# A change to a kernel

A Trainium2 kernel in raw Bass. Each change is traced through the code before it is run; then its result is given, and at the end why.

## The inputs

From the reference program:

~~~python
kernel_name = 'mk_adaln_d2_jaxref_r8_4572e6'
~~~

The reference program's inputs, by name, type and shape:

~~~text
L0_attn_x: float32 [2, 1024, 128]
L0_attn_W_r: float32 [128, 128]
L0_attn_b_r: float32 [128]
L0_attn_W_k: float32 [128, 128]
L0_attn_b_k: float32 [128]
L0_attn_W_v: float32 [128, 128]
L0_attn_b_v: float32 [128]
L0_attn_W_td: float32 [128, 128]
L0_attn_b_td: float32 [128]
L0_attn_global_decay: float32 [128]
L0_ffn_wqkv: float32 [2, 128, 1536]
L0_ffn_q_scale: float32 [2, 64]
L0_ffn_k_scale: float32 [2, 64]
L0_ffn_wo: float32 [2, 512, 128]
L0_ffn_ln_g: float32 [2, 128]
L0_ffn_ln_b: float32 [2, 128]
L0_ffn_w1: float32 [2, 128, 682]
L0_ffn_b1: float32 [2, 682]
L0_ffn_w2: float32 [2, 341, 128]
L0_ffn_b2: float32 [2, 128]
L0_c: float32 [2, 128]
L0_wmod: float32 [128, 768]
L1_attn_nu_log: float32 [64]
L1_attn_theta_log: float32 [64]
L1_attn_gamma_log: float32 [64]
L1_attn_B_re: float32 [64, 128]
L1_attn_B_im: float32 [64, 128]
L1_attn_C_re: float32 [128, 64]
L1_attn_C_im: float32 [128, 64]
L1_attn_D: float32 [128, 128]
L1_ffn_router_w: float32 [8, 128]
L1_ffn_router_bias: float32 [8]
L1_ffn_sw1: float32 [128, 256]
L1_ffn_sw3: float32 [128, 256]
L1_ffn_sw2: float32 [256, 128]
L1_ffn_ew1: float32 [8, 128, 128]
L1_ffn_ew2: float32 [8, 128, 128]
L1_c: float32 [2, 128]
L1_wmod: float32 [128, 768]
~~~

## The kernel

This version passes the check below. Parts that the changes do not touch are left out, as marked.

~~~python
from contextlib import ExitStack
import numpy as np
import concourse.bass as bass
from concourse import mybir
F32 = mybir.dt.float32
BF16 = mybir.dt.bfloat16
I32 = mybir.dt.int32
ALU = mybir.AluOpType
ACT = mybir.ActivationFunctionType
AX = mybir.AxisListType
P = 128
B, T = 2, 1024
NTOK = B * T
NT = NTOK // P
GW = 512
NG = NTOK // GW
GPB = NG // B
TPG = GW // P
LAYERS = 2
H, DH = 8, 64
W = 64
INNER = H * DH
HID = 341
HCH = [(0, 128), (128, 128), (256, 85)]
NE = 8
SEQ = 16
NCH = T // SEQ
PASSES = 4
EPS = 1e-5
TWO_PI = 6.283185
V_BR, V_BK, V_BV, V_BTD, V_GD = range(5)
V_LNG, V_LNB, V_B2 = 5, 7, 9
V_B1 = 11
V_C = 23
V_NU, V_TH, V_GAM, V_SGN = 27, 28, 29, 30
NV = 31
SA, CA, GA, SB, CB, GB = range(6)
class Steps:
    def __init__(self, eng, sem):
        self.eng, self.sem, self.base, self.n = eng, sem, 0, 0
    def did(self, ins):
        ins.then_inc(self.sem, 1)
        self.n += 1
    def sync(self):
        self.eng.wait_ge(self.sem, self.base + self.n)
    def one(self, ins):
        self.did(ins)
        self.sync()
    def enter(self, i, per):
        self.start, self.per = self.base + self.n, per
        self.base, self.n = self.start + i * per, 0
    def leave(self, times):
        assert self.n == self.per, (self.n, self.per)
        self.base, self.n = self.start + times * self.per, 0
def program(nc, a, out):
    with ExitStack() as ctx:
        def sb(name, shape, dt=F32):
            return ctx.enter_context(nc.sbuf_tensor(name, shape, dt))
        def ps(name, shape):
            return ctx.enter_context(nc.psum_tensor(name, shape, F32))
        def sem(name):
            return ctx.enter_context(nc.semaphore(name))
# ... lines 63 to 78 left out
        before = sb("before", [P, NE, NE])
        ropeb = sb("ropeb", [P, NT // B, 4, DH])
        qks = sb("qks", [P, 2, 2, DH])
        rope = sb("rope", [P, NT, 4, DH])
        half = sb("half", [P, 16])
        mod = sb("mod", [P, 2, 6, 2])
# ... lines 85 to 88 left out
        zero = sb("zero", [P, 1])
        zeros = sb("zeros", [P, P])
        zeros2 = sb("zeros2", [P, 4])
        x_cm = sb("x_cm", [P, NTOK])
# ... lines 93 to 122 left out
        pT = sb("pT", [P, H, P])
        vAB = sb("vAB", [P, 2, 2, H * (DH + 1)])
        vA, vB = (vAB[:, k, :, :].rearrange("p u (h d) -> p u h d", h=H) for k in range(2))
        ph = vAB[:, :, :, :].rearrange("p k u n -> p (k u n)")[:, 0:B * (T + 1)].rearrange("p (b t) -> p b t", b=B)
        orc = sb("orc", [P, H])
# ... lines 128 to 134 left out
        cnti = sb("cnti", [1, 8], I32)
        cntf = sb("cntf", [1, 8])
        psQK = ps("psQK", [P, 2, GW])
        psS = ps("psS", [P, 2, GW])
        psO = ps("psO", [P, 2, GW])
        psT0 = ps("psT0", [P, GW])
        psT1 = ps("psT1", [P, GW])
        names = """ld_x ld_ew ld_c ld_wr ld_wa ld_wq ld_wl ld_lru ld_moe ld_out st_out
            init silu_c mod_mm mod_fin mod_sc
            ln_t1 ln_var ln_rstd ln_norm ln_t2 ln_out
            xT_fill xT_evac
            kv_mm ek_ready gek_ready ekv_ready sb_ready den_ready r_mm r_ready rcp_ready quot_ready cur_ready x_mixed
            dve dve_b act_own pool_own fallback fallback_b rope_ready tabs_phase tabs_ready z_ready hsA_ready
            staged qk_mm sq_done ssq_done rope_ab rope_c rn_ready q_ready k_ready
            v_fill v_evac qT_fill qT_evac kT_fill kT_evac pT_fill pT_evac oT_fill oT_evac
            s_done negmax p_ready pv_done va_up va_low o_norm
            wo_done zmid hsM_ready g_mm a_mm gelu_done hg_done w2_done
            bu_mm bu_half lru_g lru_m1 lru_m2 lru_a y_done xmid_ready
            rt_mm sig_done pairs_ready better_ready comb_ready sh_mm sh_act sh_h ey_done eh_mm eh_act ey_used acc_done
            gb_mm gb_ready fx_t out_ready""".split()
        s = {n: sem(n) for n in names}
        block = ctx.enter_context(nc.Block())
        def gsl(g):
            return slice(g * GW, (g + 1) * GW)
        def bof(g):
            return g // GPB
        def ln_no(stage, g):
            return stage * NG + g
        def stat_bank(n):
            if n >= 4 * NG:
                bank = psS[:, 1, :] if late_kind(n) else psT0[:, :]
            elif n in (2 * NG, 3 * NG):
                bank = psQK[:, 1, :]
            else:
                bank = psS[:, 0, :] if n // NG == 1 and n % 2 else psT0[:, :]
            return bank.rearrange("p (n d) -> p n d", n=TPG)
        def stat_flat(n):
            return stat_bank(n).rearrange("p n d -> p (n d)")
        def w2_bank(l, g):
            return psT0[:, :] if g >= NG - 2 and l + 1 < LAYERS else psQK[:, 1, :]
        def out_bank(n):
            return psO[:, 1, :] if n >= 4 * NG and late_kind(n) else psT1[:, :]
        late_order = [(0, 0), (0, 1)]
        for g in range(NG + 1):
            late_order += [(k, h) for k, h in ((1, g - 1), (0, g + 2)) if 0 <= h < NG and (k or h > 1)]
        def late_ln(kind, g):
            return 4 * NG + late_order.index((kind, g))
        def late_kind(n):
            return late_order[n - 4 * NG][0] if n < 6 * NG - 1 else 0
        def bank_before(n):
            if n < 4 * NG + 2:
                return n
            return max([k + 1 for k in range(4 * NG, n) if late_kind(k) == late_kind(n)], default=4 * NG)
        def passed(l, i):
            return l * (NT - 1) + i + 1
        def tile(i):
            return slice(i * P, (i + 1) * P) if isinstance(i, int) else bass.ds(i * P, P)
        def some(count):
            return not (isinstance(count, int) and count <= 0)
        UNR = 3
        sg = sq[:, 0:P].rearrange("p (n e) -> p n e", n=NT)
        sel = sq[:, P:2 * P].rearrange("p (n e) -> p n e", n=NT)
        comb = sq[:, 2 * P:3 * P].rearrange("p (n e) -> p n e", n=NT)
        den = sq[:, 3 * P:3 * P + NT]
        big4 = ra[:, :].rearrange("p (n e j) -> p n e j", n=NT, e=NE)
        big5 = rb[:, :].rearrange("p (n e j) -> p n e j", n=NT, e=NE)
        sh4 = [P, NT, NE, NE]
        @block.sync
        def _(sp):
            xr = a["x"].rearrange("b t d -> (b t) d").rearrange("(n p) d -> p n d", p=P)
            for g in range(NG):
                sp.dma_start(xt[:, g * TPG:(g + 1) * TPG, :], xr[:, g * TPG:(g + 1) * TPG, :]).then_inc(s["ld_x"], 16)
            sp.dma_start(wrkv[:, :, :], a["wrkv"]).then_inc(s["ld_wr"], 16)
            sp.dma_start(tvec, a["tvec"].to_broadcast([P, T])).then_inc(s["ld_lru"], 16)
            sp.dma_start(wlru[:, :, :], a["wlru"]).then_inc(s["ld_lru"], 16)
            sp.dma_start(identb[:, :], a["identb"]).then_inc(s["ld_wa"], 16)
            sp.dma_start(ropeb[:, :, :, :], a["rope"]).then_inc(s["ld_wa"], 16)
            sp.dma_start(masks[:, :, :], a["masks"]).then_inc(s["ld_wa"], 16)
            sp.dma_start(qks[:, :, :, :], a["qks"].to_broadcast([P, 2, 2, DH])).then_inc(s["ld_wa"], 16)
            for l in range(LAYERS):
                if l:
                    sp.wait_ge(s["v_fill"], NT * l)
                sp.dma_start(wqkv[:, :], a["wqkv"][l]).then_inc(s["ld_wq"], 16)
                if l:
                    sp.wait_ge(s["z_ready"], NG * l)
                sp.dma_start(wo[:, :, :], a["wo"][l].rearrange("(c p) n -> p c n", p=P)).then_inc(s["ld_wl"], 16)
                sp.dma_start(w1[:, :], a["w1"][l]).then_inc(s["ld_wl"], 16)
                sp.dma_start(w2[:, 0:2, :], a["w2"][l, 0:256, :].rearrange("(c p) n -> p c n", p=P)).then_inc(s["ld_wl"], 16)
                sp.dma_start(w2[0:HID - 256, 2, :], a["w2"][l, 256:HID, :]).then_inc(s["ld_wl"], 16)
                if l == 0:
                    for dst, name in ((wsh[:, :, :], "wsh"), (wsh2[:, :, :], "wsh2"), (wrt[:, :], "wrt"),
                                      (before[:, :, :], "before")):
                        sp.dma_start(dst, a[name]).then_inc(s["ld_moe"], 16)
                    sp.dma_start(rbias[:, :], a["rbias"].to_broadcast([P, NE])).then_inc(s["ld_moe"], 16)
                    sp.wait_ge(s["x_mixed"], NG)
                    sp.dma_start(ew1, a["ew1"]).then_inc(s["ld_ew"], 16)
                    sp.dma_start(ew2, a["ew2"]).then_inc(s["ld_ew"], 16)
            outr = out.rearrange("b t d -> (b t) d").rearrange("(n p) d -> p n d", p=P)
            for g in range(NG):
                sp.wait_ge(s["out_ready"], TPG * (g + 1))
                sp.dma_start(outr[:, g * TPG:(g + 1) * TPG, :], big[:, 4, gsl(g)].rearrange("p (n d) -> p n d", n=TPG)).then_inc(s["st_out"], 16)
            sp.wait_ge(s["st_out"], 16 * NG)
        @block.scalar
        def _(act):
            act.dma_start(ident[:, :], a["ident"]).then_inc(s["ld_c"], 16)
            act.dma_start(vec[:, :], a["vec"]).then_inc(s["ld_c"], 16)
            act.dma_start(wmod[:, :, :], a["wmod"]).then_inc(s["ld_c"], 16)
            own = Steps(act, s["act_own"])
            act.wait_ge(s["ld_c"], 48)
            act.activation(silc[:, :], vec[:, V_C:V_C + 4], ACT.Silu).then_inc(s["silu_c"], 1)
            def ln_norm(n, src=None):
                act.wait_ge(s["ln_rstd"], n + 1)
                if n >= 2:
                    act.wait_ge(s["ln_t2"], n - 1)
                src = stat_bank(n) if src is None else src
                for k in range(TPG):
                    act.activation(lnx[:, n % 2, k, :], src[:, k, :], ACT.Identity, bias=nmr[:, n % 2, k:k + 1],
                                   scale=rst[:, n % 2, k:k + 1]).then_inc(s["ln_norm"], 1)
            def ln_out(n, dst, scale, bias):
                act.wait_ge(s["ln_t2"], n + 1)
                act.activation(dst, out_bank(n), ACT.Identity, bias=bias, scale=scale).then_inc(s["ln_out"], 1)
            def mixer_norm(g):
                ln_norm(ln_no(0, g), xt[:, g * TPG:(g + 1) * TPG, :])
            def mixer_out(g):
                act.wait_ge(s["xT_fill"], g + 1)
                act.activation(x_cm[:, gsl(g)], psT0[:, :], ACT.Copy).then_inc(s["xT_evac"], 1)
                if g == 0:
                    act.wait_ge(s["mod_sc"], 1)
                b = bof(g)
                ln_out(ln_no(0, g), hsA[:, gsl(g)], mod[:, 0, CA, b:b + 1], mod[:, 0, SA, b:b + 1])
# ... lines 265 to 277 left out
            for g in range(NG):
                act.wait_ge(s["r_mm"], g + 1)
                own.one(act.activation(rsg[:, gsl(g)], psQK[:, g % 2, :], ACT.Sigmoid, bias=vec[:, V_BR:V_BR + 1]))
                act.activation(rsg[:, gsl(g)], rsg[:, gsl(g)], ACT.Copy, scale=20.0).then_inc(s["r_ready"], 1)
            def squares(n, part):
                act.wait_ge(s["qk_mm"], 2 * n + part + 1)
                if some(n):
                    act.wait_ge(s["ssq_done"], 2 * n - 1 + part)
                act.activation(sq[:, part * INNER:(part + 1) * INNER], psQK[:, part, :], ACT.Square).then_inc(s["sq_done"], 1)
            def stack_out(g):
                b = bof(g)
                ln_out(ln_no(1, g), z[:, gsl(g)], mod[:, 0, CB, b:b + 1], mod[:, 0, SB, b:b + 1])
            act.wait_ge(s["tabs_phase"], 1)
            act.activation(tcos, tcos, ACT.Sin, scale=TWO_PI).then_inc(s["tabs_ready"], 1)
            act.activation(tsin[:, :], tsin[:, :], ACT.Sin, scale=sc[:, 8:9]).then_inc(s["tabs_ready"], 1)
            ln_norm(ln_no(1, 0))
            for g in range(NG):
                stack_out(g)
                if g + 1 < NG:
                    ln_norm(ln_no(1, g + 1))
                if g == 1:
                    squares(0, 0)
                    squares(0, 1)
            def four(bank):
                return bank[:, :].rearrange("p (c t) -> p c t", c=4)
            def v_copy(l, i, u):
                n = l * NT + i
                act.wait_ge(s["v_fill"], n + 1)
                src = psT1[:, :].rearrange("p (h d) -> p h d", h=H)
                if some(i - 1):
                    act.wait_ge(s["va_up"], passed(l, i - 2))
                act.activation(vB[:, u, :, 0:DH], src, ACT.Copy).then_inc(s["v_evac"], 1)
            def v_low(n, u):
                act.wait_ge(s["v_evac"], n + 1)
                act.activation(vA[0:64, u, :, 0:DH], vB[0:64, u, :, 0:DH], ACT.Copy).then_inc(s["va_low"], 1)
            def qk_copy(n, u):
                act.wait_ge(s["qT_fill"], n + 1)
                qd = qTp[:, :, :].rearrange("p (c e) t -> p c e t", e=2)
                for e in range(2):
                    r = slice(64 * e, 64 * e + 64)
                    act.activation(qd[r, :, e, :], four(psT0)[r], ACT.Copy).then_inc(s["qT_evac"], 1)
                act.wait_ge(s["kT_fill"], n + 1)
                act.activation(kT2[:, :, u::2, :], psT1[:, :].rearrange("p (c w t) -> p c w t", c=4, w=2),
                               ACT.Copy).then_inc(s["kT_evac"], 1)
            def exps(n, hb):
                act.wait_ge(s["negmax"], 2 * n + hb + 1)
                for h in range(4 * hb, 4 * hb + 4):
                    act.activation(prob[:, h, :], psS[:, hb, (h % 4) * P:(h % 4 + 1) * P], ACT.Exp,
                                   bias=nmx[:, h:h + 1]).then_inc(s["p_ready"], 1)
            def attn_body(l, i, u, left=2):
                n = l * NT + i
                exps(n, 1)
                act.wait_ge(s["pT_fill"], 2 * n + 1)
                act.activation(pT[:, 0:4, :], four(psT1), ACT.Copy).then_inc(s["pT_evac"], 1)
                if left > 1:
                    squares(n + 2, 0)
                act.wait_ge(s["pT_fill"], 2 * n + 2)
                act.activation(pT[:, 4:8, :], four(psT0), ACT.Copy).then_inc(s["pT_evac"], 1)
                if left > 1:
                    squares(n + 2, 1)
                if left:
                    v_copy(l, i + 1, 1 - u)
                    qk_copy(n + 1, 1 - u)
                    v_low(n + 1, 1 - u)
                    exps(n + 1, 0)
                if left == 0:
                    ln_norm(ln_no(2 + l, 0))
                act.wait_ge(s["oT_fill"], n + 1)
                act.activation(oT[:, :, tile(i)], four(psT0), ACT.Copy).then_inc(s["oT_evac"], 1)
            def mlp_ln_out(l, g):
                ln_out(ln_no(2 + l, g), hn[:, g % 2, :], vec[:, V_LNG + l:V_LNG + l + 1], vec[:, V_LNB + l:V_LNB + l + 1])
            def mlp_gelus(l, g):
                for j, (o, m) in enumerate(HCH):
                    if j == 1 and g + 1 < NG:
                        ln_norm(ln_no(2 + l, g + 1))
                    elif j == 1 and l + 1 == LAYERS:
                        ln_norm(late_ln(0, 0))
                    k = (l * NG + g) * 3 + j
                    act.wait_ge(s["g_mm"], k + 1)
                    if k >= 2:
                        act.wait_ge(s["hg_done"], k - 1)
                    c = V_B1 + 6 * l + 3 + j
                    act.activation(gel[0:m, k % 2, :], psS[0:m, k % 2, :], ACT.Gelu, bias=vec[0:m, c:c + 1]).then_inc(s["gelu_done"], 1)
            for l in range(LAYERS):
                n = l * NT
                v_copy(l, 0, 0)
                squares(n + 1, 0)
                squares(n + 1, 1)
                qk_copy(n, 0)
                v_low(n, 0)
                exps(n, 0)
                attn_body(l, 0, 0)
                attn_body(l, 1, 1)
                with act.Fori(1, NT // 2 - 1) as r:
                    attn_body(l, 2 * r, 0)
                    attn_body(l, 2 * r + 1, 1)
                attn_body(l, NT - 2, 0, 1)
                attn_body(l, NT - 1, 1, 0)
                mlp_ln_out(l, 0)
                for g in range(NG):
                    if g == NG - 1 and l + 1 < LAYERS:
                        squares((l + 1) * NT, 0)
                        squares((l + 1) * NT, 1)
                    mlp_gelus(l, g)
                    if g + 1 < NG:
                        mlp_ln_out(l, g + 1)
            def lru_out(g):
                b = bof(g)
                ln_out(late_ln(0, g), hn[:, g % 2, :], mod[:, 1, CA, b:b + 1], mod[:, 1, SA, b:b + 1])
            def expert_out(g):
                b = bof(g)
                ln_out(late_ln(1, g), hsA[:, gsl(g)], mod[:, 1, CB, b:b + 1], mod[:, 1, SB, b:b + 1])
            def shared_silu(k):
                act.wait_ge(s["sh_mm"], 2 * k + 1)
                if k >= 2:
                    act.wait_ge(s["sh_h"], k - 1)
                act.activation(gel[:, k % 2, :], psS[:, k % 2, :], ACT.Silu).then_inc(s["sh_act"], 1)
# ... lines 395 to 423 left out
        def _(pool):
            own = Steps(pool, s["pool_own"])
            pool.memset(zeros[:, :], 0.0).then_inc(s["init"], 1)
            pool.memset(half[:, :], -0.5).then_inc(s["init"], 1)
            pool.memset(kT2[:, :, :, :], 0.0).then_inc(s["init"], 1)
            pool.memset(qTp[:, :, :], 0.0).then_inc(s["init"], 1)
            pool.wait_ge(s["init"], 4)
            def copy(dst, src):
                return pool.tensor_scalar(dst, src, 1.0, 0.0, ALU.mult, ALU.add)
            def alone(k):
                pool.tensor_tensor(zeros2[:, k:k + 1], zeros[:, 0:1], zeros[:, 1:2], ALU.add)
            def ln_rstd(n):
                pool.wait_ge(s["ln_var"], n + 1)
                if n >= 2:
                    pool.wait_ge(s["ln_norm"], TPG * (n - 1))
                own.one(pool.tensor_tensor(rst[:, n % 2, :], mv[:, n % 2, :, 1], half[:, 0:TPG], ALU.pow))
                pool.tensor_tensor(nmr[:, n % 2, :], nmean[:, n % 2, :], rst[:, n % 2, :], ALU.mult).then_inc(s["ln_rstd"], 1)
            def rope_tables(l):
                for b in range(B):
                    for c in range(4):
# ... lines 444 to 446 left out
                        if c % 2 == 0:
                            i = pool.tensor_tensor(dst, src, scl.unsqueeze(1).to_broadcast([P, 8, DH]), ALU.mult)
                        else:
                            r = scl.rearrange("p (a d) -> p a d", a=2)[:, ::-1, :]
                            i = pool.tensor_tensor(dst.rearrange("p n (a d) -> p n a d", a=2),
                                                   src.rearrange("p n (a d) -> p n a d", a=2),
                                                   r.unsqueeze(1).to_broadcast([P, 8, 2, DH // 2]), ALU.mult)
                        i.then_inc(s["rope_ready"], 1)
            pool.wait_ge(s["ld_c"], 48)
# ... lines 456 to 471 left out
            def quotient(g):
                c = gsl(g)
                pool.wait_ge(s["rcp_ready"], g + 1)
                pool.tensor_tensor(ekv[:, c], ekv[:, c], gek[:, c], ALU.mult).then_inc(s["quot_ready"], 1)
            def current(g):
                c = gsl(g)
                pool.wait_ge(s["quot_ready"], g + 1)
                pool.wait_ge(s["r_ready"], g + 1)
                pool.tensor_tensor(ekv[:, c], ekv[:, c], rsg[:, c], ALU.mult).then_inc(s["cur_ready"], 1)
# ... lines 481 to 496 left out
            CH = float(np.round(C1 * 4096 * 4) / (4096 * 4))
            CL = C1 - CH
            MAGIC = 1.5 * 2 ** 23
            th = sc[:, 5:6]
            def ts(dst, src, s1, s2, o0, o1):
                own.one(pool.tensor_scalar(dst, src, s1, s2, o0, o1))
            def tt(dst, x0, x1, op):
                own.one(pool.tensor_tensor(dst, x0, x1, op))
# ... lines 505 to 532 left out
            def stage(l, i, u):
                n = l * NT + i
                if some(i - 1):
                    pool.wait_ge(s["v_fill"], n - 1)
                alone(u)
                pool.tensor_tensor(hst[:, u, :], hsA[:, tile(i)], zeros[:, :], ALU.add).then_inc(s["staged"], 1)
            for g in range(NG):
                ln_rstd(ln_no(1, g))
# ... lines 541 to 544 left out
            pool.wait_ge(s["x_mixed"], NG)
            pool.memset(vAB[:, :, :, :].rearrange("p k u (h d) -> p (k u h) d", h=H)[:, :, DH:], 1.0).then_inc(s["init"], 1)
            pool.wait_ge(s["init"], 5)
            def heads(x, part):
                return x[:, part * INNER:(part + 1) * INNER].rearrange("p (h d) -> p h d", h=H)
            def rope_sum(n, part):
                r = slice(part * INNER, (part + 1) * INNER)
                pool.wait_ge(s["rope_ab"], 4 * n + 2 * part + 2)
                pool.tensor_tensor(ra[:, r], ra[:, r], rb[:, r], ALU.add).then_inc(s["rope_c"], 1)
            def k_normed(n):
                pool.wait_ge(s["rope_c"], 2 * n + 2)
                pool.wait_ge(s["rn_ready"], n + 1)
                if some(n):
                    pool.wait_ge(s["kT_fill"], n)
                pool.tensor_tensor(heads(qkn, 1), heads(ra, 1), nw[:, 0, 8:16].unsqueeze(2).to_broadcast([P, H, DH]),
                                   ALU.mult).then_inc(s["k_ready"], 1)
            def pool_body(l, i, u, left=2):
                n = l * NT + i
                if left > 1:
                    stage(l, i + 2, u)
                if left:
                    rope_sum(n + 1, 0)
                    pool.wait_ge(s["rope_c"], 2 * n + 3)
                    pool.wait_ge(s["v_evac"], n + 1)
                    if some(n):
                        pool.wait_ge(s["pv_done"], n)
                    pool.tensor_tensor(vA[64:128, 1 - u, :, 0:DH], vB[64:128, u, :, 0:DH],
                                       zeros[64:128, 0:1].unsqueeze(2).to_broadcast([64, H, DH]), ALU.add).then_inc(s["va_up"], 1)
                    pool.wait_ge(s["va_up"], passed(l, i))
                    rope_sum(n + 1, 1)
                    k_normed(n + 1)
            for l in range(LAYERS):
                n = l * NT
                if l:
                    pool.wait_ge(s["hsA_ready"], 2 * NG * l + 2)
                    stage(l, 0, 0)
                    stage(l, 1, 1)
                for part in range(2):
                    rope_sum(n, part)
                k_normed(n)
                pool.wait_ge(s["hsA_ready"], 2 * NG * (l + 1))
                pool_body(l, 0, 0)
                pool_body(l, 1, 1)
                with pool.Fori(1, NT // 2 - 1) as r:
# ... lines 589 to 612 left out
            pool.wait_ge(s["pairs_ready"], 2)
            own.one(pool.tensor_tensor(big4, big4, before[:, :, :].unsqueeze(1).to_broadcast(sh4), ALU.mult))
            pool.tensor_tensor(big4, big4, big5, ALU.add).then_inc(s["better_ready"], 1)
        @block.vector
        def _(dve):
            own = Steps(dve, s["dve"])
            def ln_stats(n, src):
                if n >= 2:
                    dve.wait_ge(s["ln_norm"], TPG * (n - 1))
                for k in range(TPG):
                    own.did(dve.bn_stats(st6[:, k, :], src[:, k, :]))
                own.sync()
                for k in range(TPG):
                    own.did(dve.bn_aggr(mv[:, n % 2, k, :], st6[:, k, :]))
                own.sync()
                own.did(dve.tensor_scalar(nmean[:, n % 2, :], mv[:, n % 2, :, 0], -1.0, None, ALU.mult))
                dve.tensor_scalar(mv[:, n % 2, :, 1], mv[:, n % 2, :, 1], EPS, None, ALU.add).then_inc(s["ln_var"], 1)
# ... lines 630 to 635 left out
            def modulation(k):
                dve.wait_ge(s["mod_mm"], k + 1)
                own.one(dve.tensor_copy(mod[:, k, :, :], psQK[:, k, 0:12].rearrange("p (k n) -> p k n", k=6)))
                own.did(dve.tensor_scalar(mod[:, k, CA::3, :], mod[:, k, CA::3, :], 1.0, None, ALU.add))
                gk = mod[:, k, GA::3, :]
                sgn, mag = modt[:, 0, :, :], modt[:, 1, :, :]
                own.did(dve.tensor_scalar(sgn, gk, 0.0, 2.0, ALU.is_ge, ALU.mult))
                own.one(dve.scalar_tensor_tensor(out=mag, in0=gk, scalar=-1.0, in1=gk, op0=ALU.mult, op1=ALU.max))
                own.one(dve.tensor_scalar(sgn, sgn, -1.0, None, ALU.add))
                own.one(dve.scalar_tensor_tensor(out=gk, in0=mag, scalar=0.25, in1=sgn, op0=ALU.max, op1=ALU.mult))
                dve.tensor_copy(zero[:, 0:1], mod[:, k, 0, 0:1]).then_inc(s["mod_fin"], 1)
            modulation(0)
            def ln(n):
                dve.wait_ge(s["ln_t1"], n - NG + 1)
                ln_stats(n, stat_bank(n))
            for g in range(2, NG):
                ln_stats(ln_no(0, g), xt[:, g * TPG:(g + 1) * TPG, :])
            for g in range(NG):
# ... lines 654 to 658 left out
                dve.wait_ge(s["ekv_ready"], g + 1)
                td = sc[:, 0:1].to_broadcast([P, GW])
                last = g * GW - 1
                first = g % GPB == 0
# ... lines 663 to 674 left out
            def at(j):
                return ph[:, :, j:j + SEQ * (NCH - 1) + 1:SEQ]
            both = [own, Steps(dve, s["dve_b"])]
            both[1].did(dve.memset(vst[:, 1, :], 0.0))
            def membrane_pass(steps):
                for j in range(SEQ):
                    for b in range(B):
                        steps[b].sync()
                        steps[b].did(dve.scalar_tensor_tensor(out=vst[:, b, :], in0=at(j)[:, b, :], scalar=-0.3,
                                                              in1=cur[:, b, :, j], op0=ALU.mult, op1=ALU.add))
                    for b in range(B):
                        steps[b].sync()
                        steps[b].did(dve.scalar_tensor_tensor(out=at(j + 1)[:, b, :], in0=at(j)[:, b, :], scalar=-1.0,
                                                              in1=vst[:, b, :], op0=ALU.is_lt, op1=ALU.subtract))
# ... lines 689 to 700 left out
            def checked_pass(steps):
# ... lines 702 to 713 left out
                one(dve.tensor_copy(cnti[0:1, 0:1], cntf[0:1, 4:5]))
                return dve.value_load(cnti[0:1, 0:1], min_val=0, max_val=P * B * NCH)
            changed = checked_pass(both)
            with dve.If(changed != 0):
# ... lines 718 to 729 left out
            def add_spikes(g):
                b, o = bof(g), (g % GPB) * GW
                own.one(dve.tensor_scalar(ekv[:, gsl(g)], ph[:, b, 1 + o:1 + o + GW], -1.0, mod[:, 0, GA, b:b + 1],
                                          ALU.is_lt, ALU.mult))
                dve.wait_ge(s["xT_evac"], g + 1)
                dve.tensor_tensor(x_cm[:, gsl(g)], x_cm[:, gsl(g)], ekv[:, gsl(g)], ALU.add).then_inc(s["x_mixed"], 1)
# ... lines 736 to 742 left out
            def shifted(dst, src, g, name):
                o = g * GW
                dve.tensor_copy(dst[0:64, o:o + GW], src[0:64, o:o + GW]).then_inc(s[name], 1)
                w = GW - (g % GPB == GPB - 1)
                dve.tensor_copy(dst[64:128, o + 1:o + 1 + w], src[64:128, o:o + w]).then_inc(s[name], 1)
# ... lines 748 to 752 left out
            def heads(x):
                return x.rearrange("p (h d) -> p h d", h=H)
            def rope_product(n, slot, part, c):
                r = slice(part * INNER, (part + 1) * INNER)
                dve.wait_ge(s["sq_done"], 2 * n + part + 1)
                if some(n):
                    dve.wait_ge(s[("q_ready", "k_ready")[part]], n)
                if c == 0:
                    i = dve.tensor_tensor(heads(ra[:, r]), heads(psQK[:, part, :]),
                                          rope[:, slot, 2 * part, :].unsqueeze(1).to_broadcast([P, H, DH]), ALU.mult)
                else:
                    i = dve.tensor_tensor(rb[:, r].rearrange("p (h a d) -> p h a d", h=H, a=2),
                                          psQK[:, part, :].rearrange("p (h a d) -> p h a d", h=H, a=2)[:, :, ::-1, :],
                                          rope[:, slot, 2 * part + 1, :].rearrange("p (a d) -> p a d", a=2).unsqueeze(1)
                                          .to_broadcast([P, H, 2, DH // 2]), ALU.mult)
                i.then_inc(s["rope_ab"], 1)
# ... lines 769 to 796 left out
            def first_newton(n):
                newton(n, 0)
                newton(n, 1)
            def norm_rest(n, slot, between):
# ... lines 801 to 809 left out
                dve.wait_ge(s["rn_ready"], n + 1)
                dve.wait_ge(s["rope_c"], 2 * n + 1)
                if some(n):
                    dve.wait_ge(s["qT_fill"], n)
                dve.tensor_tensor(heads(qkn[:, 0:INNER]), heads(ra[:, 0:INNER]),
                                  nw[:, 0, 0:8].unsqueeze(2).to_broadcast([P, H, DH]), ALU.mult).then_inc(s["q_ready"], 1)
            for g in range(NG):
                if g == 2:
# ... lines 818 to 823 left out
            NORM_STEPS = 4 + 3 * UNR - 1
            def mid(l, g):
                n = l * NG + g
                dve.wait_ge(s["wo_done"], n + 1)
                dve.tensor_tensor(z[:, gsl(g)], z[:, gsl(g)], psQK[:, 0, :], ALU.add).then_inc(s["zmid"], 1)
                dve.wait_ge(s["zmid"], n + 1)
                shifted(hsM, z, g, "hsM_ready")
            def attn_body(l, i, left=2):
                n = l * NT + i
                def negmax(hb):
                    dve.wait_ge(s["s_done"], 2 * n + hb + 1)
                    dve.tensor_reduce(nmx[:, 4 * hb:4 * hb + 4], psS[:, hb, :].rearrange("p (h k) -> p h k", h=4),
                                      AX.X, ALU.max, negate=True).then_inc(s["negmax"], 1)
                negmax(0)
                if left:
                    norm_rest(n + 1, i + 1, lambda: negmax(1))
                else:
                    negmax(1)
                    ln(ln_no(2 + l, 0))
                if left == 1:
                    mid(l, 0)
                if left > 1:
                    norm_first(n + 2, i + 2)
                ov = psO[:, :, 0:4 * (DH + 1)].rearrange("p b (h d) -> p b h d", h=4)
                dve.wait_ge(s["pv_done"], n + 1)
                own.did(dve.reciprocal(orc[:, :].rearrange("p (b h) -> p b h", b=2), ov[:, :, :, DH]))
                if left > 1:
                    newton(n + 2, 0)
                own.sync()
                if some(n):
                    dve.wait_ge(s["oT_fill"], n)
                dve.tensor_tensor(osb[:, :].rearrange("p (b h d) -> p b h d", b=2, h=4), ov[:, :, :, 0:DH],
                                  orc[:, :].rearrange("p (b h) -> p b h", b=2).unsqueeze(3).to_broadcast([P, 2, 4, DH]),
                                  ALU.mult).then_inc(s["o_norm"], 1)
                if left > 1:
                    newton(n + 2, 1)
# ... lines 860 to 917 left out
            for g in range(NG):
# ... lines 919 to 931 left out
                last = g * GW - 1
                dve.tensor_tensor_scan(z[:, gsl(g)], sc[:, 7:8].to_broadcast([P, GW]), ra[:, 0:GW],
                                       0.0 if g % GPB == 0 else z[:, last:last + 1], ALU.mult, ALU.add).then_inc(s["lru_g"], 1)
                dve.wait_ge(s["lru_g"], g + 1)
# ... lines 936 to 944 left out
            def compare_scores():
                dve.wait_ge(s["sig_done"], 1)
                dve.wait_ge(s["gb_mm"], 2)
                own.did(dve.tensor_copy(osb[:, 0:2 * P], psQK[:, 1, P:3 * P]))
                own.one(dve.tensor_tensor(sel, sg, rbias[:, :].unsqueeze(1).to_broadcast([P, NT, NE]), ALU.add))
                for pairs, op in ((big4, ALU.is_equal), (big5, ALU.is_gt)):
                    dve.tensor_tensor(pairs, sel.unsqueeze(2).to_broadcast(sh4), sel.unsqueeze(3).to_broadcast(sh4),
                                      op).then_inc(s["pairs_ready"], 1)
            def weigh_experts():
# ... lines 954 to 964 left out
                own.did(dve.tensor_scalar(dn3, dn2, -0.5, 0.5, ALU.mult, ALU.add))
                own.one(dve.tensor_tensor(comb, comb, den.unsqueeze(2).to_broadcast([P, NT, NE]), ALU.mult))
                own.one(dve.tensor_tensor(sel, sel, dn3.unsqueeze(2).to_broadcast([P, NT, NE]), ALU.mult))
                dve.tensor_tensor(comb, comb, sel, ALU.add).then_inc(s["comb_ready"], 1)
                dve.wait_ge(s["comb_ready"], 1)
# ... lines 970 to 985 left out
            for g in range(NG):
# ... lines 987 to 1000 left out
                own.one(dve.tensor_tensor(acc[:, g * TPG:(g + 1) * TPG, :], acc[:, g * TPG:(g + 1) * TPG, :],
                                          osb[:, bof(g) * P:(bof(g) + 1) * P].unsqueeze(1).to_broadcast([P, TPG, P]), ALU.mult))
                dve.wait_ge(s["fx_t"], g + 1)
                i = dve.tensor_tensor(big[:, 4, gsl(g)], big[:, 4, gsl(g)], (psT0, psT1)[g % 2][:, :], ALU.add)
                i.then_inc(s["out_ready"], TPG)
        @block.tensor
        def _(pe):
            mm = pe.matmul
            def four(dst, src):
                for k in range(TPG):
                    i = pe.transpose(dst[:, k * P:(k + 1) * P], src(k), ident[:, :])
                return i
            def ln_t1(n, src):
                if n > 2 * NG:
                    pe.wait_ge(s["ln_norm"], TPG * bank_before(n))
                four(stat_flat(n), lambda k: src[:, k * P:(k + 1) * P]).then_inc(s["ln_t1"], 1)
            def ln_t2(n):
                pe.wait_ge(s["ln_norm"], TPG * (n + 1))
                if n:
                    pe.wait_ge(s["ln_out"], bank_before(n))
                four(out_bank(n), lambda k: lnx[:, n % 2, k, :]).then_inc(s["ln_t2"], 1)
            pe.wait_ge(s["ld_c"], 48)
            pe.wait_ge(s["ld_x"], 16 * NG)
            def mixer_turn(g):
                if g:
                    pe.wait_ge(s["xT_evac"], g)
                four(psT0, lambda k: xt[:, g * TPG + k, :]).then_inc(s["xT_fill"], 1)
            def receptance(g):
                if g >= 2:
                    pe.wait_ge(s["r_ready"], g - 1)
                pe.wait_ge(s["mod_fin"], min(g, 1) + 1)
                mm(psQK[:, g % 2, :], wrkv[:, 0, :], hsA[:, gsl(g)], start=True, stop=True).then_inc(s["r_mm"], 1)
            mixer_turn(0)
            pe.wait_ge(s["silu_c"], 1)
            def modulation(k):
                for j in range(6):
                    i = mm(psQK[:, k, j * 2:j * 2 + 2], wmod[:, k, j * P:(j + 1) * P],
                           silc[:, 2 * k:2 * k + 2], start=True, stop=True)
                i.then_inc(s["mod_mm"], 1)
# ... lines 1040 to 1057 left out
            def proj_qk(n, u, part):
                pe.wait_ge(s["staged"], n + 1)
                if some(n):
                    pe.wait_ge(s["rope_ab"], 4 * n - 2 + 2 * part)
                    pe.wait_ge(s["sq_done"], 2 * n - 1 + part)
                mm(psQK[:, part, :], hst[:, u, :], wqkv[:, part * INNER:(part + 1) * INNER], start=True,
                   stop=True).then_inc(s["qk_mm"], 1)
            def keep_clock(times, bank):
                for _ in range(times):
                    mm(bank, identb[:, :], masks[:, 0:4, :], start=True, stop=True)
# ... lines 1068 to 1086 left out
            def proj_v(n, u, first=False):
                if not first:
                    pe.wait_ge(s["pT_evac"], 2 * n - 1)
                mm(psT1[:, :], hst[:, u, :], wqkv[:, 2 * INNER:3 * INNER], start=True, stop=True).then_inc(s["v_fill"], 1)
            def turn_qk(n, first=False):
                pe.wait_ge(s["q_ready"], n + 1)
                if not first:
                    pe.wait_ge(s["pT_evac"], 2 * n)
                four(psT0, lambda k: qkn[:, k * P:(k + 1) * P]).then_inc(s["qT_fill"], 1)
                pe.wait_ge(s["k_ready"], n + 1)
                pe.wait_ge(s["v_evac"], n + 1)
                four(psT1, lambda k: qkn[:, INNER + k * P:INNER + (k + 1) * P]).then_inc(s["kT_fill"], 1)
            def scores(n, i, u):
                pe.wait_ge(s["qT_evac"], 2 * n + 2)
                pe.wait_ge(s["kT_evac"], n + 1)
                for hb in range(2):
                    mm(psS[:, hb, :], identb[:, :], masks[:, i, :].unsqueeze(1).to_broadcast([P, 4, P]), start=True, stop=False,
                       skip_group_check=True)
                    for h in range(4 * hb, 4 * hb + 4):
                        c = slice((h % 4) * P, (h % 4 + 1) * P)
                        kA = kT2[:, h // 2, 1:3, :] if u else kT2[:, h // 2, 0::3, :]
                        mm(psS[0:64, hb, c], qTp[:, h, 0:64], kA, start=False, stop=True, skip_group_check=True)
                        j = mm(psS[64:128, hb, c], qTp[:, h, 64:128], kT2[:, h // 2, u::2, :], start=False, stop=True,
                               skip_group_check=True)
                    j.then_inc(s["s_done"], 1)
            def out_proj(l, g):
                if g:
                    pe.wait_ge(s["zmid"], l * NG + g)
                for c in range(4):
                    i = mm(psQK[:, 0, :], wo[:, c, :], oT[:, c, gsl(g)], start=(c == 0), stop=(c == 3))
                i.then_inc(s["wo_done"], 1)
            def turn(l, g):
                pe.wait_ge(s["hsM_ready"], 2 * (l * NG + g + 1))
                ln_t1(ln_no(2 + l, g), hsM[:, gsl(g)])
            def attn_body(l, i, u, left=2):
                n = l * NT + i
                if left > 1:
                    proj_qk(n + 2, u, 0)
                if left == 1:
                    pe.wait_ge(s["ld_wl"], 16 * 4 * (l + 1))
                    pe.wait_ge(s["rope_ab"], 4 * NT * (l + 1) - 2)
                    out_proj(l, 0)
                if left == 0:
                    pe.wait_ge(s["rope_ab"], 4 * NT * (l + 1))
                    turn(l, 0)
                pe.wait_ge(s["p_ready"], 8 * n + 4)
                pe.wait_ge(s["kT_evac"], n + 1)
                four(psT1, lambda k: prob[:, k, :]).then_inc(s["pT_fill"], 1)
                if left > 1:
                    proj_qk(n + 2, u, 1)
                pe.wait_ge(s["p_ready"], 8 * n + 8)
                if some(n):
                    pe.wait_ge(s["oT_evac"], n)
                four(psT0, lambda k: prob[:, 4 + k, :]).then_inc(s["pT_fill"], 1)
                if left == 0:
                    out_proj(l, 1)
                if left:
                    proj_v(n + 1, 1 - u)
                    turn_qk(n + 1)
                if some(i):
                    pe.wait_ge(s["va_up"], passed(l, i - 1))
                if some(n):
                    pe.wait_ge(s["o_norm"], n)
                pe.wait_ge(s["pT_evac"], 2 * n + 2)
                pe.wait_ge(s["va_low"], n + 1)
                for w in range(2):
                    for h in range(H):
                        j = mm(psO[64 * w:64 * w + 64, h // 4, (h % 4) * (DH + 1):(h % 4 + 1) * (DH + 1)],
                               pT[:, h, 64 * w:64 * w + 64], (vA, vB)[w][:, u, h, :], start=True, stop=True)
                j.then_inc(s["pv_done"], 1)
                if left:
                    scores(n + 1, i + 1, 1 - u)
                    pe.wait_ge(s["qT_evac"], 2 * n + 4)
                else:
                    pe.wait_ge(s["pT_evac"], 2 * n + 2)
                    keep_clock(4, psS[:, 0, :])
                pe.wait_ge(s["o_norm"], n + 1)
                four(psT0, lambda k: osb[:, k * P:(k + 1) * P]).then_inc(s["oT_fill"], 1)
            def late_t1(kind, g):
                if kind == 0:
                    pe.wait_ge(s["x_mixed"], NG + g + 1)
                else:
                    pe.wait_ge(s["xmid_ready"], g + 1)
                ln_t1(late_ln(kind, g), x_cm[:, gsl(g)])
            for l in range(LAYERS):
                n = l * NT
                pe.wait_ge(s["ln_out"], ln_no(1 + l, NG - 1) + 1)
                proj_v(n, 0, True)
                proj_qk(n + 1, 1, 0)
                proj_qk(n + 1, 1, 1)
                if l:
                    pe.wait_ge(s["z_ready"], NG * l)
                turn_qk(n, True)
                scores(n, 0, 0)
                attn_body(l, 0, 0)
                attn_body(l, 1, 1)
                with pe.Fori(1, NT // 2 - 1) as r:
                    attn_body(l, 2 * r, 0)
                    attn_body(l, 2 * r + 1, 1)
                attn_body(l, NT - 2, 0, 1)
                attn_body(l, NT - 1, 1, 0)
                keep_clock(3, psS[:, 0, :])
                pe.wait_ge(s["oT_evac"], NT * (l + 1))
                ln_t2(ln_no(2 + l, 0))
                turn(l, 1)
                for g in range(NG):
                    n = l * NG + g
                    if g == NG - 1 and l + 1 < LAYERS:
                        pe.wait_ge(s["ld_wq"], 16 * (l + 2))
                        pe.wait_ge(s["zmid"], n + 1)
                        pe.wait_ge(s["z_ready"], n - 1)
                        proj_qk((l + 1) * NT, 0, 0)
                        proj_qk((l + 1) * NT, 0, 1)
                    elif g == NG - 1:
                        late_t1(0, 0)
                    pe.wait_ge(s["ln_out"], ln_no(2 + l, g) + 1)
# ... lines 1203 to 1230 left out
            def router(g):
                pe.wait_ge(s["ln_out"], late_ln(1, g) + 1)
                for n in range(g * TPG, (g + 1) * TPG):
                    i = mm(psQK[:, 1, n * NE:(n + 1) * NE], hsA[:, n * P:(n + 1) * P], wrt[:, :], start=True, stop=True)
                i.then_inc(s["rt_mm"], 1)
            pe.wait_ge(s["ld_moe"], 16 * 5)
            pe.wait_ge(s["z_ready"], NG * LAYERS)
            for b in range(B):
                mm(psQK[:, 1, (b + 1) * P:(b + 2) * P], mod[:, 1, GB, b:b + 1].to_broadcast([P, P]), ident[:, :], start=True,
                   stop=True).then_inc(s["gb_mm"], 1)
            for g in range(NG + 1):
# ... lines 1242 to 1265 left out
            def shared_up(k):
                g, j = divmod(k, 2)
                if k >= 2:
                    pe.wait_ge(s["sh_act"], k - 1)
                    pe.wait_ge(s["sh_h"], k - 1)
                mm(psS[:, k % 2, :], wsh[:, 0, j * P:(j + 1) * P], hsA[:, gsl(g)], start=True, stop=True).then_inc(s["sh_mm"], 1)
                mm(psO[:, k % 2, :], wsh[:, 1, j * P:(j + 1) * P], hsA[:, gsl(g)], start=True, stop=True).then_inc(s["sh_mm"], 1)
            def expert_up(k):
                g, e = divmod(k, NE)
                if k >= 2:
                    pe.wait_ge(s["eh_act"], k - 1)
                mm(psQK[:, k % 2, :], ew1[:, e, :], hsA[:, gsl(g)], start=True, stop=True).then_inc(s["eh_mm"], 1)
# ... lines 1278 to 1316 left out
def shape_constants():
# ... lines 1318 to 1321 left out
    off = (q < key) | (q > key + W)
    masks = np.zeros((P, NT, P), np.float32)
    for n in range(NT):
        none = off | ((key < 0) if n % (NT // B) == 0 else False)
        masks[:, n, :] = np.where(none, -1e30, 0.0)
    half_idx = np.arange(0, DH, 2, dtype=np.float32)
    inv = (1.0 / np.float32(10000.0) ** (half_idx / np.float32(DH))).astype(np.float32)
    t = np.arange(T, dtype=np.float32)
    fr = t[:, None] * inv[None, :]
    fr = np.concatenate([fr, fr], -1).astype(np.float32)
    base = ((half_idx + np.float32(0.4 * DH)) / np.float32(1.4 * DH)).astype(np.float32)
    power = ((t - T // 2) / np.float32(W // 2)).astype(np.float32)
    scl = base[None, :].astype(np.float64) ** power[:, None].astype(np.float64)
    scl = np.concatenate([scl, scl], -1)
    sign = np.where(np.arange(DH) < DH // 2, -1.0, 1.0)
    cos, sin = np.cos(fr.astype(np.float64)), np.sin(fr.astype(np.float64)) * sign
    tab = np.stack([cos * scl * 8.0, sin * scl * 8.0, cos / scl, sin / scl], 1)
    rope = tab.reshape(T // P, P, 4, DH).transpose(1, 0, 2, 3).astype(np.float32)
    before = np.broadcast_to((np.arange(NE)[None, :] < np.arange(NE)[:, None]).astype(np.float32), (P, NE, NE))
    return {
        "ident": np.eye(P, dtype=np.float32), "identb": np.eye(P).astype(bf), "masks": masks.astype(bf),
        "rope": np.ascontiguousarray(rope), "before": np.ascontiguousarray(before),
        "tvec": np.arange(T, dtype=np.float32)[None, :],
    }
def layout(i):
    def pad(v):
        return np.concatenate([v, np.zeros(P - v.shape[0], np.float32)])
    def col(n):
        return np.asarray(i[n])
    cols = [col("L0_attn_b_r"), col("L0_attn_b_k"), col("L0_attn_b_v"), col("L0_attn_b_td"), col("L0_attn_global_decay")]
    cols += [*col("L0_ffn_ln_g"), *col("L0_ffn_ln_b"), *col("L0_ffn_b2")]
# ... lines 1353 to 1380 left out
def kernel(**inputs):
    import concourse.bacc as _bacc
    from concourse.bass_utils import run_bass_kernel_spmd as _run
    nc = _bacc.Bacc("TRN2", target_bir_lowering=False, num_devices=1)
    arrays = layout(inputs)
    args = {n: nc.dram_tensor(f"in_{n}", v.shape, mybir.dt.from_np(v.dtype), kind="ExternalInput").ap() for n, v in arrays.items()}
    out = nc.dram_tensor("out_0", (B, T, P), F32, kind="ExternalOutput").ap()
    program(nc, args, out)
    r = _run(nc, [{f"in_{n}": v for n, v in arrays.items()}], core_ids=[0])
    return r.results[0]["out_0"]
~~~

## The check

Each version is built for the chip and then run in the instruction-level simulator with its race detector on. The run must end, and the outputs must be finite and agree with the reference within bounds. A version can fail by a data race, a semaphore race, a deadlock, NaN or inf, wrong values, a read of memory that it has not written, or a refusal by the build. The simulator fills memory that was never written with NaN and refuses most reads of bytes that still belong to an earlier tile.

## Change 1, to the kernel above

~~~diff
--- before.py
+++ after.py
@@ -147,7 +147,7 @@
             dve dve_b act_own pool_own fallback fallback_b rope_ready tabs_phase tabs_ready z_ready hsA_ready
             staged qk_mm sq_done ssq_done rope_ab rope_c rn_ready q_ready k_ready
             v_fill v_evac qT_fill qT_evac kT_fill kT_evac pT_fill pT_evac oT_fill oT_evac
-            s_done negmax p_ready pv_done va_up va_low o_norm
+            s_done negmax p_ready pv_done va_up0 va_up1 va_low0 va_low1 o_norm
             wo_done zmid hsM_ready g_mm a_mm gelu_done hg_done w2_done
             bu_mm bu_half lru_g lru_m1 lru_m2 lru_a y_done xmid_ready
             rt_mm sig_done pairs_ready better_ready comb_ready sh_mm sh_act sh_h ey_done eh_mm eh_act ey_used acc_done
@@ -185,8 +185,6 @@
             if n < 4 * NG + 2:
                 return n
             return max([k + 1 for k in range(4 * NG, n) if late_kind(k) == late_kind(n)], default=4 * NG)
-        def passed(l, i):
-            return l * (NT - 1) + i + 1
         def tile(i):
             return slice(i * P, (i + 1) * P) if isinstance(i, int) else bass.ds(i * P, P)
         def some(count):
@@ -229,6 +227,15 @@
                     sp.wait_ge(s["x_mixed"], NG)
                     sp.dma_start(ew1, a["ew1"]).then_inc(s["ld_ew"], 16)
                     sp.dma_start(ew2, a["ew2"]).then_inc(s["ld_ew"], 16)
+                    sp.wait_ge(s["init"], 5)
+                for i in range(NT):
+                    n, u = l * NT + i, i % 2
+                    sp.wait_ge(s["v_evac"], n + 1)
+                    sp.dma_start(vA[0:64, u, :, :], vB[0:64, u, :, :]).then_inc(s[f"va_low{u}"], 16)
+                    if i + 1 < NT:
+                        if n:
+                            sp.wait_ge(s["pv_done"], n)
+                        sp.dma_start(vA[64:128, 1 - u, :, :], vB[64:128, u, :, :]).then_inc(s[f"va_up{u}"], 16)
             outr = out.rearrange("b t d -> (b t) d").rearrange("(n p) d -> p n d", p=P)
             for g in range(NG):
                 sp.wait_ge(s["out_ready"], TPG * (g + 1))
@@ -300,16 +307,14 @@
                     squares(0, 1)
             def four(bank):
                 return bank[:, :].rearrange("p (c t) -> p c t", c=4)
-            def v_copy(l, i, u):
+            def v_copy(l, i, u, k):
                 n = l * NT + i
                 act.wait_ge(s["v_fill"], n + 1)
                 src = psT1[:, :].rearrange("p (h d) -> p h d", h=H)
                 if some(i - 1):
-                    act.wait_ge(s["va_up"], passed(l, i - 2))
+                    act.wait_ge(s[f"va_up{u}"], 16 * (l * (NT // 2 - u) + k))
+                    act.wait_ge(s[f"va_low{u}"], 16 * (l * (NT // 2) + k))
                 act.activation(vB[:, u, :, 0:DH], src, ACT.Copy).then_inc(s["v_evac"], 1)
-            def v_low(n, u):
-                act.wait_ge(s["v_evac"], n + 1)
-                act.activation(vA[0:64, u, :, 0:DH], vB[0:64, u, :, 0:DH], ACT.Copy).then_inc(s["va_low"], 1)
             def qk_copy(n, u):
                 act.wait_ge(s["qT_fill"], n + 1)
                 qd = qTp[:, :, :].rearrange("p (c e) t -> p c e t", e=2)
@@ -324,7 +329,7 @@
                 for h in range(4 * hb, 4 * hb + 4):
                     act.activation(prob[:, h, :], psS[:, hb, (h % 4) * P:(h % 4 + 1) * P], ACT.Exp,
                                    bias=nmx[:, h:h + 1]).then_inc(s["p_ready"], 1)
-            def attn_body(l, i, u, left=2):
+            def attn_body(l, i, u, k, left=2):
                 n = l * NT + i
                 exps(n, 1)
                 act.wait_ge(s["pT_fill"], 2 * n + 1)
@@ -336,9 +341,8 @@
                 if left > 1:
                     squares(n + 2, 1)
                 if left:
-                    v_copy(l, i + 1, 1 - u)
+                    v_copy(l, i + 1, 1 - u, k + u)
                     qk_copy(n + 1, 1 - u)
-                    v_low(n + 1, 1 - u)
                     exps(n + 1, 0)
                 if left == 0:
                     ln_norm(ln_no(2 + l, 0))
@@ -360,19 +364,18 @@
                     act.activation(gel[0:m, k % 2, :], psS[0:m, k % 2, :], ACT.Gelu, bias=vec[0:m, c:c + 1]).then_inc(s["gelu_done"], 1)
             for l in range(LAYERS):
                 n = l * NT
-                v_copy(l, 0, 0)
+                v_copy(l, 0, 0, 0)
                 squares(n + 1, 0)
                 squares(n + 1, 1)
                 qk_copy(n, 0)
-                v_low(n, 0)
                 exps(n, 0)
-                attn_body(l, 0, 0)
-                attn_body(l, 1, 1)
+                attn_body(l, 0, 0, 0)
+                attn_body(l, 1, 1, 0)
                 with act.Fori(1, NT // 2 - 1) as r:
-                    attn_body(l, 2 * r, 0)
-                    attn_body(l, 2 * r + 1, 1)
-                attn_body(l, NT - 2, 0, 1)
-                attn_body(l, NT - 1, 1, 0)
+                    attn_body(l, 2 * r, 0, r)
+                    attn_body(l, 2 * r + 1, 1, r)
+                attn_body(l, NT - 2, 0, NT // 2 - 1, 1)
+                attn_body(l, NT - 1, 1, NT // 2 - 1, 0)
                 mlp_ln_out(l, 0)
                 for g in range(NG):
                     if g == NG - 1 and l + 1 < LAYERS:
@@ -564,13 +567,6 @@
                     stage(l, i + 2, u)
                 if left:
                     rope_sum(n + 1, 0)
-                    pool.wait_ge(s["rope_c"], 2 * n + 3)
-                    pool.wait_ge(s["v_evac"], n + 1)
-                    if some(n):
-                        pool.wait_ge(s["pv_done"], n)
-                    pool.tensor_tensor(vA[64:128, 1 - u, :, 0:DH], vB[64:128, u, :, 0:DH],
-                                       zeros[64:128, 0:1].unsqueeze(2).to_broadcast([64, H, DH]), ALU.add).then_inc(s["va_up"], 1)
-                    pool.wait_ge(s["va_up"], passed(l, i))
                     rope_sum(n + 1, 1)
                     k_normed(n + 1)
             for l in range(LAYERS):
@@ -1118,7 +1114,7 @@
             def turn(l, g):
                 pe.wait_ge(s["hsM_ready"], 2 * (l * NG + g + 1))
                 ln_t1(ln_no(2 + l, g), hsM[:, gsl(g)])
-            def attn_body(l, i, u, left=2):
+            def attn_body(l, i, u, k, left=2):
                 n = l * NT + i
                 if left > 1:
                     proj_qk(n + 2, u, 0)
@@ -1144,11 +1140,11 @@
                     proj_v(n + 1, 1 - u)
                     turn_qk(n + 1)
                 if some(i):
-                    pe.wait_ge(s["va_up"], passed(l, i - 1))
+                    pe.wait_ge(s[f"va_up{1 - u}"], 16 * (l * (NT // 2 - 1 + u) + k + u))
                 if some(n):
                     pe.wait_ge(s["o_norm"], n)
                 pe.wait_ge(s["pT_evac"], 2 * n + 2)
-                pe.wait_ge(s["va_low"], n + 1)
+                pe.wait_ge(s[f"va_low{u}"], 16 * (l * (NT // 2) + k + 1))
                 for w in range(2):
                     for h in range(H):
                         j = mm(psO[64 * w:64 * w + 64, h // 4, (h % 4) * (DH + 1):(h % 4 + 1) * (DH + 1)],
@@ -1178,13 +1174,13 @@
                     pe.wait_ge(s["z_ready"], NG * l)
                 turn_qk(n, True)
                 scores(n, 0, 0)
-                attn_body(l, 0, 0)
-                attn_body(l, 1, 1)
+                attn_body(l, 0, 0, 0)
+                attn_body(l, 1, 1, 0)
                 with pe.Fori(1, NT // 2 - 1) as r:
-                    attn_body(l, 2 * r, 0)
-                    attn_body(l, 2 * r + 1, 1)
-                attn_body(l, NT - 2, 0, 1)
-                attn_body(l, NT - 1, 1, 0)
+                    attn_body(l, 2 * r, 0, r)
+                    attn_body(l, 2 * r + 1, 1, r)
+                attn_body(l, NT - 2, 0, NT // 2 - 1, 1)
+                attn_body(l, NT - 1, 1, NT // 2 - 1, 0)
                 keep_clock(3, psS[:, 0, :])
                 pe.wait_ge(s["oT_evac"], NT * (l + 1))
                 ln_t2(ln_no(2 + l, 0))
~~~

### Trace

1. The diff, in order:
   - Names: `va_up`, `va_low` become `va_up0/1`, `va_low0/1`.
   - `passed` is deleted.
   - SP: a wait on `init` 5, then per layer 16 tiles of SBUF-to-SBUF DMAs, vB low half to `vA[0:64, u]` and vB upper half to `vA[64:128, 1 - u]`.
   - ACT: `v_copy` gains `k` and its `va_up` wait becomes two waits; `v_low` and its three calls go; `attn_body` gains `k`.
   - Pool: the `rope_c`, `v_evac`, `pv_done` waits, the upper copy and its own wait go.
   - PE: `attn_body` gains `k`; the two waits before the PV matmuls change.

2. Names and counts of semaphores. The printed uses of `passed`, `va_up`, `va_low` are all rewritten, and every f-string gives a name in the new list. The list holds well under 256 names.

3. Operands. `vA[0:64, u, :, :]` and `vB[0:64, u, :, :]` are both F32 [64, 8, 65], 520 contiguous floats per partition, partitions in dim 0. No cast, no PSUM, no transpose: legal for a DMA issued from SP. Each moves few descriptors.

4. New bytes: column DH. The old copies took `0:DH`; the DMA takes all 65. Who writes column 64 of vB? Pool's memset of 1.0 over `DH:`, for both k and u, incrementing `init` to 5. `sp.wait_ge(s["init"], 5)` stands before the first tile DMA. The DMA rewrites 1.0 over 1.0. That memset itself follows `x_mixed` NG, so DVE's reads of the alias `ph` are over. Columns 0:DH of vB come from `v_copy`, awaited by `v_evac` n + 1. Nothing unwritten is read.

5. Increments per layer. Upper DMAs run for i = 0..14: parity 0 has 8, parity 1 has 7, which is `NT // 2 - u`. Lower DMAs: 8 for each parity.

6. ACT waits, for tile i = 2j+u with i >= 2. The vB[u] slot was last read by low(i-2) and up(i-2), each number j in the layer.
   - Body i=1, k=0, u=1: `v_copy(l, 2, 0, 1)` waits 16 on both. Correct.
   - Body i=2, k=1: `v_copy(l, 3, 1, 1)` waits 16 on parity 1.
   - Middle, r=4, body 9: tile 10, k=5, wait 80 for sources 0..8.
   - Last, body 14, k=7: tile 15 waits 112, and parity 1 has i=1..13, seven.
   - Layer 1, tile 3: `va_up1` 16*(7+1)=128, `va_low1` 16*(8+1)=144. Both right.

7. Tiles 0 and 1 of layer 1 have no such wait. Could `v_copy` overwrite vB while a layer 0 DMA reads it? PE waits for low(14) before PV(14), and for up(14) and low(15) before PV(15). `proj_v(16)` is issued after them, and the Trainium skill's TensorE page says matmuls start and complete in program order. So `v_fill` 17 carries those completions to ACT.

8. PE waits. Tile i needs up(i-1), parity 1-u.
   - i=1, k=0, u=1: `va_up0` 16*(0+1)=16, from i=0.
   - i=2, k=1, u=0: `va_up1` 16, from i=1.
   - i=9, k=4, u=1: `va_up0` 80, sources 0,2,4,6,8.
   - i=15, k=7: `va_up0` 128, eight sources.
   - Layer 1, i=1: base 8, giving 144; i=2: base 7, giving 128.
   - `va_low{u}`: i=0 gives 16, i=15 gives 128, layer 1 i=0 gives 144.

   All agree with step 5. PE also reads vB directly in PV(n), and `turn_qk` waits for `v_evac` n + 1, so losing `v_low` leaves that read covered.

9. Writes over earlier readers of vA. low(n) overwrites what PV(n-2) read: `v_evac` n + 1 follows `v_fill` n + 1, and `proj_v(n)` sits in body n-1 after PV(n-2). up(n) overwrites the slot PV(n-1) read: SP waits `pv_done` n. The previous DMA into either slot was awaited by PE before that PV, so DMA over DMA is ordered too. At n=16, `pv_done` 16 covers PV(15). Tile 0's upper half is unfilled by these DMAs; in layer 0 it holds finite `ph` values plus the 1.0 column, and the mask zeroes those keys.

10. Two DMAs in flight on one semaphore? The DMA page warns that one's early engine completions can satisfy a wait meant for the other. Take `va_up0`: i=0 and i=2. up(2) needs `v_evac` 3, hence `v_copy(2)`, which waited for 16 on both `va_up0` and `va_low0`. low(2) follows the same evac. Across layers, up0(14) and up0(16): PE waited for the first before PV(15), and the second waits for `pv_done` 16. low1(15) and low1(17): awaited before PV(15). up1(13) and up1(17): awaited before PV(14). low0(14) and low0(16): likewise. Never two per semaphore.

11. Deadlock through SP's single queue? Order is low(0), up(0), low(1), up(1)... PV(i) needs up(i-1), which needs PV(i-2), and low(i), which needs `v_copy(i)`, which needs up(i-2), which needs PV(i-3). Every edge points back. In layer 0 the wait for `init` 5 follows the weight loads and depends only on work that needs none of the tile DMAs. SP reaches layer 1's `wqkv` after `v_evac` 16; PE wants `ld_wq` only in the MLP. `z_ready` 16's worth of work, NG = 4 counts, needs layer 0 alone, and layer 1's low(0) is needed only after PE itself waited for `z_ready`. No cycle.

12. Removed Pool waits. Did `rope_c` 2n + 3 guard more than the copy? `rope_sum(n+1, 0)` and `rope_sum(n+1, 1)` touch disjoint halves of ra and rb, the second has its own `rope_ab` wait, and `k_normed` waits for `rope_c` 2n + 4. Could part 1's increment meet DVE's wait for part 0? Each Q7 core takes its instructions in FIFO order and an instruction completes when all eight cores have finished, so part 0 cannot complete later. DVE's rewrite of ra waits for `q_ready` and `k_ready`; `stage` has its `v_fill` wait. The new code does not rely on Pool reaching any copy.

13. Left out: newton, norm_first and norm_rest in part, so the order of DVE's writes to `nw` against `k_normed` cannot be fully checked. The printed `k_ready` waits do not rest on the removed copy. ACT's removed `v_low` preceded `exps(n+1, 0)`, whose prob slots are freed by `pT_fill` 2n + 1, already awaited.

14. Weighing: no fault found. The riskiest new access is `v_copy` overwriting vB[u] while the DMAs read it, closed by the two waits at `16 * (... + k)`, with the layer boundary closed by PE's waits before PV. The remaining risk lies in unprinted dependencies on Pool's old pacing. The forecast is a pass.

Verdict before the run: it passes the check (chance of passing: 88 in 100).

### Result

The version passed the check. It also gave the right result on a Trainium2 chip.

## Why change 1 passed

A near version failed with a semaphore race:

~~~text
SemaphoreRace: PE (I-4594) waits for semaphore $171 va_low >= 16, which can be met by SP (I-78) (incremented it to 16) and also by SP (I-81) (incremented it to 32): on hardware the wait may pass after either.
~~~

From that version to this one (the hunks that bear on the fault; 6 others are left out):

~~~diff
--- before.py
+++ after.py
@@ -148,5 +148,5 @@
             staged qk_mm sq_done ssq_done rope_ab rope_c rn_ready q_ready k_ready
             v_fill v_evac qT_fill qT_evac kT_fill kT_evac pT_fill pT_evac oT_fill oT_evac
-            s_done negmax p_ready pv_done va_up va_low o_norm
+            s_done negmax p_ready pv_done va_up0 va_up1 va_low0 va_low1 o_norm
             wo_done zmid hsM_ready g_mm a_mm gelu_done hg_done w2_done
             bu_mm bu_half lru_g lru_m1 lru_m2 lru_a y_done xmid_ready
@@ -234,9 +232,9 @@
                     n, u = l * NT + i, i % 2
                     sp.wait_ge(s["v_evac"], n + 1)
-                    sp.dma_start(vA[0:64, u, :, :], vB[0:64, u, :, :]).then_inc(s["va_low"], 16)
+                    sp.dma_start(vA[0:64, u, :, :], vB[0:64, u, :, :]).then_inc(s[f"va_low{u}"], 16)
                     if i + 1 < NT:
                         if n:
                             sp.wait_ge(s["pv_done"], n)
-                        sp.dma_start(vA[64:128, 1 - u, :, :], vB[64:128, u, :, :]).then_inc(s["va_up"], 16)
+                        sp.dma_start(vA[64:128, 1 - u, :, :], vB[64:128, u, :, :]).then_inc(s[f"va_up{u}"], 16)
             outr = out.rearrange("b t d -> (b t) d").rearrange("(n p) d -> p n d", p=P)
             for g in range(NG):
@@ -310,11 +308,11 @@
             def four(bank):
                 return bank[:, :].rearrange("p (c t) -> p c t", c=4)
-            def v_copy(l, i, u):
+            def v_copy(l, i, u, k):
                 n = l * NT + i
                 act.wait_ge(s["v_fill"], n + 1)
                 src = psT1[:, :].rearrange("p (h d) -> p h d", h=H)
                 if some(i - 1):
-                    act.wait_ge(s["va_up"], 16 * passed(l, i - 2))
-                    act.wait_ge(s["va_low"], 16 * (n - 1))
+                    act.wait_ge(s[f"va_up{u}"], 16 * (l * (NT // 2 - u) + k))
+                    act.wait_ge(s[f"va_low{u}"], 16 * (l * (NT // 2) + k))
                 act.activation(vB[:, u, :, 0:DH], src, ACT.Copy).then_inc(s["v_evac"], 1)
             def qk_copy(n, u):
@@ -1143,9 +1141,9 @@
                     turn_qk(n + 1)
                 if some(i):
-                    pe.wait_ge(s["va_up"], 16 * passed(l, i - 1))
+                    pe.wait_ge(s[f"va_up{1 - u}"], 16 * (l * (NT // 2 - 1 + u) + k + u))
                 if some(n):
                     pe.wait_ge(s["o_norm"], n)
                 pe.wait_ge(s["pT_evac"], 2 * n + 2)
-                pe.wait_ge(s["va_low"], 16 * (n + 1))
+                pe.wait_ge(s[f"va_low{u}"], 16 * (l * (NT // 2) + k + 1))
                 for w in range(2):
                     for h in range(H):
~~~

The copies of V now run as SP DMAs, and consecutive tiles' copies can be in flight together. Low(1) needs only `v_evac` 2. `v_copy` for tile 1 skips the copy waits because of `if some(i - 1)`, and `proj_v(n + 1, 1 - u)` stands before PE's wait for the low copy in body 0. So low(0) and low(1) can overlap.

The near version put both on one `va_low`. The message says PE's wait for 16 can be met by I-78 or I-81. They take `va_low` to 16 and to 32, so they are low(0) and low(1), the first two DMAs that increment it. The DMA skill page gives the rule: engines finish independently, so DMAs in flight together need separate semaphores where a wait counts one and not the other.

Here `va_low{u}` and `va_up{u}` split by parity. Two DMAs on one of these semaphores are never in flight together. Low(2) and up(2) need `v_copy` for tile 2, which waits for 16 on both `va_up0` and `va_low0`. The same holds further on through `16 * (l * (NT // 2 - u) + k)` and `16 * (l * (NT // 2) + k)`. At the layer boundary PE's waits before the PV matmuls precede `proj_v` of tile 16.

The thresholds count 8 low copies per parity and layer, and 8 and 7 upper ones. In layer 1, PE's waits for i=1 and i=2 are 144 on `va_up0` and 128 on `va_up1`, as issued.

The trace in hindsight. The forecast was right. Step 10 decided it: it asked whether two DMAs share a semaphore in flight and closed this with tile 2's waits. The counts in steps 5, 6 and 8 recount correctly, and step 7 covers the layer boundary.

Step 1 is false in "its three calls": the diff removes two calls of `v_low`, `v_low(n + 1, 1 - u)` and `v_low(n, 0)`. Step 6 is false in that low(i-2) and up(i-2) were the last readers of vB[u]: PV(i-2) reads it too, through `(vA, vB)[w]`. That read is covered, since `proj_v` of tile i is issued after PV(i-2) and `v_copy` waits for its `v_fill`.

Step 11 is false in "`z_ready` 16's worth of work": the wait is `NG * l`, which is 4 for layer 1. Its conclusion of no cycle still stands.

Step 13 rested on left-out lines of `newton`, `norm_first` and `norm_rest`. The pass settles for the simulator, and the correct chip run supports, that losing Pool's old waits broke nothing there.

To carry over. When engine copies become DMAs that share a completion semaphore, check whether a later DMA can be issued before the wait for the earlier one, with nothing that orders it after the earlier one's completion. If it can, look for separate semaphores and recount each threshold per parity and per layer.
